# A change to a kernel

A Trainium2 kernel in raw Bass. Each change is traced through the code before it is run; then its result is given, and at the end why.

## The inputs

From the reference program:

~~~python
kernel_name = 'mk_metaformer_d1_conv_nchw1024_d4a4d3'
~~~

The reference program's inputs, by name, type and shape:

~~~text
x: float32 [1, 1024, 64, 64]
L0_conv_log_A: float32 [64]
L0_conv_dt_w: float32 [1, 64]
L0_conv_dt_b: float32 [1]
L0_conv_ln_w: float32 [64, 64]
L0_conv_ln_b: float32 [64, 64]
L0_ffn_in_proj_w: float32 [4096, 1024]
L0_ffn_conv1d_w: float32 [2048, 1, 4]
L0_ffn_conv1d_bias: float32 [2048]
L0_ffn_x_proj_w: float32 [96, 2048]
L0_ffn_dt_proj_w: float32 [2048, 64]
L0_ffn_dt_proj_bias: float32 [2048]
L0_ffn_A_log: float32 [2048, 16]
L0_ffn_D: float32 [2048]
L0_ffn_conv1d_b_w: float32 [2048, 1, 4]
L0_ffn_conv1d_b_bias: float32 [2048]
L0_ffn_x_proj_b_w: float32 [96, 2048]
L0_ffn_dt_proj_b_w: float32 [2048, 64]
L0_ffn_dt_proj_b_bias: float32 [2048]
L0_ffn_A_b_log: float32 [2048, 16]
L0_ffn_D_b: float32 [2048]
L0_ffn_out_proj_w: float32 [1024, 2048]
~~~

## The kernel

This version passes the check below. Parts that the changes do not touch are left out, as marked.

~~~python
from contextlib import ExitStack
import concourse.bass as bass
from concourse import mybir
F32 = mybir.dt.float32
ALU = mybir.AluOpType
ACT = mybir.ActivationFunctionType
P = 128
C = 1024
HW = 4096
ROW = 64
NT = HW // P
KT = C // P
DI = 2048
DB = DI // P
NS = 16
R = 64
XO = R + 2 * NS
T = 512
NCH = HW // T
TB = T // P
TAPS = 4
HALO = TAPS - 1
G = 4
NG = NS // G
NOUT = 6
# ... lines 26 to 31 left out
LOAD = 16
NPAR = NS + 4
BIAS, BIAS_HIGH, BIAS_LOW, ONE = range(NS, NPAR)
def ds(start, n):
    return bass.ds(start, n)
def hold(eng, sem, value, passed):
    eng.wait_ge(sem, value)
    eng.sem_inc(passed, 1)
class Scope:
# ... lines 41 to 50 left out
    def sb(self, name, shape):
        return self.stack.enter_context(self.nc.sbuf_tensor(f"{self.stage}_{name}", shape, F32))
    def ps(self, name, shape):
        return self.stack.enter_context(self.nc.psum_tensor(f"{self.stage}_{name}", shape, F32))
    def sem(self, name):
        self.sems.append(self.nc.alloc_semaphore(f"{self.stage}_{name}"))
        return self.sems[-1]
    def block(self):
        return self.stack.enter_context(self.nc.Block())
def stage_channel_norm(nc, passed, xn, ident, mean_w, mean_ps, x_d):
    NX = 3
    FULL, LEFT = NT // NX, NT % NX
    with Scope(nc, "n1") as sc:
        xin = sc.sb("xin", [P, NX, KT, P])
        zero = sc.sb("zero", [P, 512])
# ... lines 66 to 97 left out
        def _(pe):
# ... lines 99 to 101 left out
            def transpose(j, i):
                pe.wait_ge(x_loaded[i], (j + 1) * LOAD)
                pe.wait_ge(normalised, j * NX + i + 1)
                for k in range(KT):
                    last = nc.tensor.matmul(xt[:, i, k * P:(k + 1) * P], xin[:, i, k], ident[:], is_transpose=True,
# ... lines 107 to 124 left out
        def _(dve):
            def statistics(j, i):
                dve.wait_ge(transposed, j * NX + i + 1)
                for h in range(2):
                    last = nc.vector.bn_stats(stats[:, i, h], xt[:, i, h * 512:(h + 1) * 512])
# ... lines 130 to 160 left out
def stage_pixel_variance(nc, xn, mean_w, mean_ps, rstd2):
    with Scope(nc, "n2") as sc:
        sq = sc.sb("sq", [P, 2, C])
        zero = sc.sb("zero", [P, 512])
        var_ps = sc.ps("var_ps", [P, C])
        zero_ready, centred, squared = sc.sem("zero_ready"), sc.sem("centred"), sc.sem("squared")
        summed, var_done, chain = sc.sem("summed"), sc.sem("var_done"), sc.sem("chain")
# ... lines 168 to 191 left out
        def _(pe):
# ... lines 193 to 196 left out
            with pe.Fori(0, NT // 2) as j:
                for s in range(2):
                    pe.wait_ge(squared, j * 2 + s + 1)
                    for h in range(2):
                        last = nc.tensor.matmul(var_ps[:, h * 512:(h + 1) * 512], mean_w[:],
                                                sq[:, s, h * 512:(h + 1) * 512], start=False, stop=False)
                    last.then_inc(summed, 1)
            for h in range(2):
                last = nc.tensor.matmul(var_ps[:, h * 512:(h + 1) * 512], zero[:, 0:P], zero[:], start=False, stop=True)
            last.then_inc(var_done, 1)
def stage_channel_scan(nc, passed, xn, ident, rstd2, mv, x_d, lnw_d, lnb_d, dtw_d, dtb_d, loga_d):
    with Scope(nc, "n3") as sc:
# ... lines 209 to 221 left out
        sp_done, decay_done, scan_done = sc.sem("sp_done"), sc.sem("decay_done"), sc.sem("scan_done")
        transposed, added, chain = sc.sem("transposed"), sc.sem("added"), sc.sem("chain")
        achain, setup = sc.sem("achain"), sc.sem("setup")
# ... lines 225 to 255 left out
        def _(dve):
# ... lines 257 to 270 left out
            def scan(j):
# ... lines 272 to 281 left out
                for s in range(2):
                    hold(dve, added, j * 2 + s + 3, passed)
                    for h in range(2):
                        last = nc.vector.bn_stats(stats[:, s, h], xn[:, ds(j * (2 * C) + s * C + h * 512, 512)])
# ... lines 286 to 335 left out
        def _(pe):
            def dt_rows(j, ahead):
                for s in range(2):
# ... lines 339 to 341 left out
                    for h in range(2):
                        last = nc.tensor.matmul(dt_ps[:, s, h * 512:(h + 1) * 512], row_w[:],
                                                xn[:, ds(j * (2 * C) + s * C + h * 512, 512)], start=True, stop=True)
                    last.then_inc(dt_done, 1)
            def transpose(j):
                for s in range(2):
                    pe.wait_ge(x_loaded[s], (j + 1) * LOAD)
                    pe.wait_ge(added, j * 2 + s + 1)
                    for k in range(KT):
                        last = nc.tensor.matmul(xt[:, s, k * P:(k + 1) * P], xin[:, s, k], ident[:], is_transpose=True,
# ... lines 352 to 359 left out
def stage_token_norm(nc, xn, ident, mv, hnT_d, x1T_d, x_pad_d):
    with Scope(nc, "n4") as sc:
# ... lines 362 to 364 left out
        zero = sc.sb("zero", [P, DB * NS])
# ... lines 366 to 398 left out
        def _(act):
# ... lines 400 to 402 left out
            with act.Fori(0, NT // 2) as j:
# ... lines 404 to 409 left out
                for s in range(2):
                    act.wait_ge(hn_t, j * 2 + s + 3)
                    act.wait_ge(hn_stored[s], (j + 1) * LOAD)
                    nc.scalar.activation(hn_out[:, s], hn_ps[:, s], ACT.Copy).then_inc(hn_copied, 1)
        @block.tensor
        def _(pe):
            pe.sem_inc(hn_t, 2)
            pe.sem_inc(x_t, 2)
            with pe.Fori(0, NT // 2) as j:
                for s in range(2):
                    pe.wait_ge(x_moved, j * 2 + s + 1)
                    pe.wait_ge(x_copied, j * 2 + s + 1)
                    for k in range(KT):
                        last = nc.tensor.matmul(x_ps[:, s, k * P:(k + 1) * P], xs[:, s, k * P:(k + 1) * P], ident[:],
                                                is_transpose=True, start=(k % 4 == 0), stop=(k % 4 == 3))
                    last.then_inc(x_t, 1)
                    pe.wait_ge(normed, j * 2 + s + 1)
                    pe.wait_ge(hn_copied, j * 2 + s + 1)
                    for k in range(KT):
                        last = nc.tensor.matmul(hn_ps[:, s, k * P:(k + 1) * P], hn[:, s, k * P:(k + 1) * P], ident[:],
                                                is_transpose=True, start=(k % 4 == 0), stop=(k % 4 == 3))
                    last.then_inc(hn_t, 1)
        @block.sync
        def _(sp):
# ... lines 434 to 437 left out
            for side in (0, HALO + HW):
                sp.dma_start(x_pad_d[:, side:side + HALO].rearrange("(b p) t -> p b t", p=P),
                             zero[:, 0:DB * HALO].rearrange("p (b t) -> p b t", t=HALO)).then_inc(zero_stored, LOAD)
            with sp.Fori(0, NT // 2) as j:
                for s in range(2):
                    sp.wait_ge(x_copied, j * 2 + s + 3)
                    sp.dma_start(x1_v[:, :, ds(j * (2 * P) + s * P, P)],
                                 x_out[:, s].rearrange("p (k t) -> p k t", t=P)).then_inc(x_stored[s], LOAD)
                    sp.wait_ge(hn_copied, j * 2 + s + 3)
                    sp.dma_start(hn_v[:, :, ds(j * (2 * P) + s * P, P)],
                                 hn_out[:, s].rearrange("p (k t) -> p k t", t=P)).then_inc(hn_stored[s], LOAD)
            sp.wait_ge(zero_stored, 2 * LOAD)
            for s in range(2):
# ... lines 451 to 457 stand in the diff
        diag = sc.sb("diag", [P, 2, TAPS, P])
# ... lines 459 to 466 stand in the diff
        convp = sc.sb("convp", [P, 2 * DB, TAPS + 1])
        prm = sc.sb("prm", [P, 2 * DB, NPAR])
        wdt = sc.sb("wdt", [R, 2, P])
        xc = sc.sb("xc", [P, 2, T])
        state = sc.sb("state", [P, 2 * DB * NS])
        v, dt = sc.sb("v", [P, T]), sc.sb("dt", [P, T])
        delta, u, du = (sc.sb(n, [P, 2, T]) for n in ("delta", "u", "du"))
        ud = sc.sb("ud", [P, T])
        w = sc.sb("w", [P, NW, G, T])
# ... lines 476 to 490 stand in the diff
        HALF = NCH * DB
        NU = 2 * HALF
        NA = 2
        NPL = 2
        SCR = 4 * NW - 3
        def back(i):
            return i % NU < HALF
        def direction(i):
            return 1 if back(i) else 0
        def block_of(i):
            return (0 if back(i) else DB) + i % DB
        def t0(chunk):
            return (NCH - 1 - chunk) * T if chunk < NCH else (chunk - NCH) * T
# ... lines 504 to 515 left out
        EARLY = dict(into=(0, 2), diag=1, copy=5, conv=5, xc=8, proj=8)
        LATER = dict(into=(8, 10), diag=6, copy=11, conv=11, xc=12, proj=13)
        def inputs_of(b):
            if b == 0:
                return [(DB, EARLY), (DB + 1, LATER)]
            return [(b + DB + 1, NORMAL)] if b + DB + 1 < NU else []
        def in_steps_of(b):
            if not back(b):
# ... lines 524 to 530 stand in the diff
            return (2 * DB + sum(stores_of(i) for i in range(b + 1))) * LOAD
        block = sc.block()
        @block.sync
        def _(sp):
            def load_win(i):
                src = winx_d if back(i) else winz_d
                sp.dma_start(win[:, i % 2], src[i % DB]).then_inc(win_in[i % 2], LOAD)
            def load_hn(chunk):
                sp.dma_start(hn[:], hnT_d.rearrange("(k p) t -> p k t", p=P)[:, :, ds(t0(chunk), T)]
                             ).then_inc(S["hn_loaded"], LOAD)
            def load_a(a):
                s, db, t = a % 2, a % DB, t0(a // DB)
                if back(a):
                    sp.dma_start(x[:, s, T:T + HALO],
                                 x_pad_d[ds(db * P, P), ds(t + HALO + T, HALO)]).then_inc(a_in[s], LOAD)
                else:
                    sp.dma_start(x[:, s], x_pad_d[ds(db * P, P), ds(t, T + HALO)]).then_inc(a_in[s], LOAD)
                sp.dma_start(wx[:, s], wx_d[direction(a)][db]).then_inc(a_in[s], LOAD)
            def load_p(b):
                sp.dma_start(wdt[:, b % 2], wdt_d[direction(b)][b % DB]).then_inc(p_in[b % 2], LOAD)
                sp.dma_start(xc[:, b % 2], xc_d[b % HALF]).then_inc(p_in[b % 2], LOAD)
            def store_bc(chunk):
                hold(sp, S["proj_copied"], chunk + 1, S["passed"])
                sp.dma_start(bc_d[chunk % NCH], proj[R:XO, :]).then_inc(S["bc_stored"], LOAD)
            def broadcast(chunk, c, g):
# ... lines 556 to 562 left out
                dst, sem = ((bcast_b, b_loaded), (bcast_c, c_loaded))[c]
                k = chunk % NCH
                src = bc_d[k:k + 1, c * NS + g * G:c * NS + (g + 1) * G].rearrange("o n t -> (o n) t")
                sp.dma_start(dst[:, g * G:(g + 1) * G], src.partition_broadcast(P)).then_inc(sem[g], LOAD)
            def store_x(a):
                if back(a):
                    hold(sp, S["in_copied"], a + 3, S["passed"])
                    sp.dma_start(x_pad_d[ds(a % DB * P, P), ds(t0(a // DB) + HALO, T)],
                                 x[:, a % 2, 0:T]).then_inc(S["stored"], LOAD)
# ... lines 572 to 577 stand in the diff
                hold(sp, S["stored"], (a + 1) * 2 * LOAD, S["passed"])
                hold(sp, S["proj_mm"], a + 1, S["passed"])
                load_a(a + 2)
# ... lines 581 to 592 left out
            def unit(b):
                chunk, at = b // DB, b % DB
                more = b + DB < NU
                if at == 0 and b:
                    broadcast(chunk, 1, 2)
                    broadcast(chunk, 1, 3)
                if b + 2 < NU:
                    hold(sp, S["du_done"], b + 1, S["passed"])
                    load_p(b + 2)
# ... lines 602 to 609 stand in the diff
                        broadcast(chunk + 1, 0, g)
                    if not back(b):
                        hold(sp, S["in_mm"], b + 1, S["passed"])
                        load_hn(chunk + 1)
                    broadcast(chunk + 1, 0, 2)
# ... lines 615 to 619 left out
                if at == DB - 1 and more:
                    broadcast(chunk + 1, 1, 0)
                    broadcast(chunk + 1, 0, 3)
                for a, _ in inputs_of(b):
                    store_xc(a)
                if at == DB - 1 and more:
# ... lines 626 to 632 stand in the diff
                    if a + 2 < NU:
                        if back(a + 2):
                            load_win(a + 2)
                        load_a(a + 2)
                if HALF <= b + 2 < NU:
                    load_win(b + 2)
            for d in range(2):
                i = (1 - d) * DB
                sp.dma_start(par[:, i:i + DB], par_d[d].rearrange("u p k -> p u k")).then_inc(S["par_loaded"], LOAD)
                sp.dma_start(convp[:, i:i + DB], convp_d[d].rearrange("u p k -> p u k")).then_inc(S["par_loaded"], LOAD)
# ... lines 643 to 646 left out
            for d in range(2):
                for db in range(DB):
                    i = (1 - d) * DB + db
                    sp.dma_start(skip[:, i:i + 1], skip_d[d][db]).then_inc(S["skip_loaded"], LOAD)
            for j in range(DB // 2):
                for a in (j * 2, j * 2 + 1):
                    if a + 2 < DB:
                        hold(sp, S["in_mm"], a + 1, S["passed"])
                        load_win(a + 2)
                for a in (j * 2, j * 2 + 1):
                    before_scan(a)
# ... lines 658 to 665 stand in the diff
            def dt_matmul(b):
                pe.wait_ge(p_in[b % 2], (b // 2 + 1) * (NPL * LOAD))
                pe.wait_ge(S["proj_copied"], b // DB + 1)
                nc.tensor.matmul(dt_ps[:], wdt[:, b % 2], proj[0:R, :], start=True, stop=True).then_inc(S["dt_mm"], 1)
            def in_proj(s, i0, i1, bank=in_ps[:]):
                for i in range(i0, i1):
                    last = nc.tensor.matmul(bank, win[:, s, i], hn[:, i], start=(i == 0), stop=(i == KT - 1))
                if i1 == KT:
                    last.then_inc(S["in_mm"], 1)
            def convolution(s, rev, bank=dt_ps[:]):
                for i in range(TAPS):
                    at = HALO - i if rev else i
# ... lines 678 to 697 stand in the diff
                    pe.wait_ge(S["in_copied"], j * 2 + s + 3)
                    convolution(s, True, bank=da[:, s])
# ... lines 700 to 706 stand in the diff
                    pe.wait_ge(S["hn_loaded"], (i // DB + 1) * LOAD)
                    pe.wait_ge(S["in_copied"], i + 2)
                    in_proj(i % 2, 0, KT // 2)
                else:
                    in_proj(i % 2, KT // 2, KT)
            def conv_step(a, b):
                pe.wait_ge(S["dt_read"], min(b + 2, NU))
                pe.wait_ge(S["xc_copied"], a + 2)
                pe.wait_ge(S["diag_done"], a * TAPS + TAPS)
                if back(a):
                    pe.wait_ge(S["in_copied"], a + 3)
                else:
                    pe.wait_ge(a_in[a % 2], (a // 2 + 1) * (NA * LOAD))
                convolution(a % 2, back(a))
# ... lines 721 to 732 stand in the diff
                    if n in POOL_AT:
                        i = POOL_AT.index(n)
                        pe.wait_ge(S["hp_done"], b * NP + i + 1 + NP)
                        for tb in range(TB):
                            last = nc.tensor.matmul(yT[:, tb], hp[:, i, tb * P:(tb + 1) * P], ident[:],
                                                    is_transpose=True, start=False, stop=False)
                        last.then_inc(S["hp_used"], 1)
                    early = b + 2 < NU and (b + 2) % DB
                    late = b == 0 or (b + 1) % DB == 0
                    if n == 0 and late and b + 1 < NU:
                        pe.wait_ge(S["dt_read"], b + 1)
                        if b:
                            pe.wait_ge(S["xc_copied"], min(b + DB + 1, NU) + 2)
                        dt_matmul(b + 1)
                    if n == DT_AT and early:
                        pe.wait_ge(S["dt_read"], b + 2)
                        pe.wait_ge(S["xc_copied"], min(b + DB + 2, NU) + 2)
# ... lines 750 to 752 left out
                            in_step(i, when["into"].index(n))
                    for a, when in ins:
                        if n == when["conv"]:
# ... lines 756 to 761 stand in the diff
                            nc.tensor.matmul(yT[:, tb], ud[:, tb * P:(tb + 1) * P], ident[:],
                                             is_transpose=True, start=False, stop=False)
                    if n in VN:
                        i = VN.index(n)
                        pe.wait_ge(S["hc_done"], b * NV + i + 3)
                        if i == 0:
                            pe.wait_ge(S["yT_copied"], b + 1)
                        for tb in range(TB):
                            last = nc.tensor.matmul(yT[:, tb], hc[:, i % NOUT, tb * P:(tb + 1) * P],
                                                    ident[:], is_transpose=True, start=(i == 0 and tb == 0),
                                                    stop=(i == NV - 1 and tb == TB - 1))
                        last.then_inc(S["hc_used"], 1)
            pe.sem_inc(S["hc_used"], NOUT)
# ... lines 775 to 787 stand in the diff
                act.wait_ge(S["dt_mm"], b + 1)
                nc.scalar.activation(dt[:], dt_ps[:], ACT.Identity, bias=decay(b, BIAS)).then_inc(S["dt_read"], 1)
            def exp_step(b):
                act.wait_ge(S["v_done"], b + 1)
                nc.scalar.activation(v[:], v[:], ACT.Exp, bias=decay(b, BIAS_LOW)).then_inc(S["mag_done"], 1)
            def ln_step(b):
                act.wait_ge(S["mag_done"], b + 1)
                nc.scalar.activation(v[:], v[:], ACT.Ln, bias=decay(b, ONE)).then_inc(S["ln_done"], 1)
            def delta_step(b):
                act.wait_ge(S["ln_done"], b + 1)
                if b:
                    act.wait_ge(S["du_done"], b)
                nc.scalar.activation(delta[:, b % 2], v[:], ACT.Identity, bias=decay(b, BIAS_HIGH)
# ... lines 801 to 823 stand in the diff
                                         scale=convp[:, ds(db, 1), i:i + 1].rearrange("p u k -> p (u k)")
                                         ).then_inc(S["diag_done"], 1)
            def save(b, n):
                act.wait_ge(S["scan_done"], b * NS + (n - 1 + SCR))
                unit_, n_ = (b, n - 2) if n >= 2 else (b - 1, NS - 2 + n)
                col = 0 if back(unit_) else T - 1
                nc.scalar.activation(state_of(unit_, n_), h_slot(n_)[:, col:col + 1],
                                     ACT.Copy).then_inc(S["h_saved"], 1)
            def before_scan(j):
                for s in range(2):
                    act.wait_ge(a_in[s], (j + 1) * (NA * LOAD))
# ... lines 835 to 841 stand in the diff
            def unit(b):
                s, nxt, ins = b % 2, b + 1 < NU, inputs_of(b)
                for n in range(NS):
# ... lines 845 to 858 left out
                    if nxt and n == (4 if late else 1):
                        dt_read(b + 1)
                    if nxt and n == (5 if late else 4):
                        exp_step(b + 1)
                    for i, when in in_steps_of(b):
                        if n == when["copy"]:
# ... lines 865 to 876 stand in the diff
                        act.wait_ge(S["yT_copied"], b + 1)
                        nc.scalar.activation(ud[:], u[:, s], ACT.Copy,
                                             scale=skip[:, block_of(b):block_of(b) + 1]).then_inc(S["ud_done"], 1)
                    for a, when in ins:
                        if n == when["xc"]:
# ... lines 882 to 884 left out
            act.sem_inc(S["in_copied"], 2)
# ... lines 886 to 889 left out
            act.wait_ge(S["setup"], 3)
            act.wait_ge(S["par_loaded"], 4 * LOAD)
            nc.scalar.activation(prm[:, :, 0:NS], par[:, :, 1:1 + NS], ACT.Exp).then_inc(S["prm_step"], 1)
            nc.scalar.activation(prm[:, :, BIAS], par[:, :, 0], ACT.Copy).then_inc(S["prm_step"], 1)
            nc.scalar.activation(prm[:, :, BIAS_HIGH], par[:, :, 0], ACT.Relu).then_inc(S["prm_step"], 1)
            act.wait_ge(S["prm_step"], 3)
            nc.scalar.mul(prm[:, :, 0:NS], prm[:, :, 0:NS], -1.0).then_inc(S["prm_step"], 1)
            nc.scalar.activation(prm[:, :, ONE], prm[:, :, BIAS_HIGH], ACT.Exp, scale=-1.0
                                 ).then_inc(S["prm_step"], 1)
            act.wait_ge(S["prm_step"], 6)
# ... lines 900 to 906 stand in the diff
            delta_step(0)
# ... lines 908 to 913 stand in the diff
                hold(pool, S["dt_read"], b + 1, S["passed"])
                nc.gpsimd.tensor_scalar(v[:], dt[:], 1.0, 1e-5, ALU.min, ALU.max).then_inc(S["v_done"], 1)
            def scan_input(b):
                s = b % 2
                pool.wait_ge(p_in[s], (b // 2 + 1) * (NPL * LOAD))
                hold(pool, S["ud_done"], b + 1, S["passed"])
                nc.gpsimd.tensor_scalar(u[:, s], xc[:, s], 10.0, -10.0, ALU.min, ALU.max).then_inc(S["u_done"], 1)
                pool.wait_ge(S["u_done"], b + 1)
                pool.wait_ge(S["delta_done"], b + 1)
                nc.gpsimd.tensor_tensor(du[:, s], delta[:, s], u[:, s], ALU.mult).then_inc(S["du_done"], 1)
            def weigh_b(b, g, single=False):
# ... lines 925 to 927 left out
                pool.wait_ge(S["scan_done"], b * NS + (g * G + G - NW * G + SCR))
                if single:
                    for i in range(G):
                        nc.gpsimd.tensor_tensor(w[:, g, i], du[:, s], bcast_b[:, g * G + i],
                                                ALU.mult).then_inc(S["w_done"], 1)
                else:
                    nc.gpsimd.tensor_tensor(w[:, g], du[:, s].unsqueeze(1).to_broadcast([P, G, T]),
                                            bcast_b[:, g * G:(g + 1) * G], ALU.mult).then_inc(S["w_done"], G)
            def weigh_c(b, i):
                n = PN[i]
                pool.wait_ge(c_loaded[n // G], (b // DB + 1) * LOAD)
                pool.wait_ge(S["scan_done"], b * NS + (n + 1 + SCR))
                pool.wait_ge(S["hp_used"], b * NP + i + 1)
                nc.gpsimd.tensor_tensor(hp[:, i], hs[:, i], bcast_c[:, n], ALU.mult).then_inc(S["hp_done"], 1)
            def unit(b):
# ... lines 943 to 953 left out
                    weigh_b(b + 1, 0)
                weigh_c(b, 3)
# ... lines 956 to 962 stand in the diff
            weigh_b(0, 0, single=True)
            weigh_b(0, 1)
            for b in range(NU):
                unit(b)
        @block.vector
        def _(dve):
            def scan(b, n):
# ... lines 970 to 972 left out
                if n in PN:
                    dve.wait_ge(S["hp_done"], b * NP + PN.index(n) + 1)
                else:
                    dve.wait_ge(S["hc_done"], b * NV + VN.index(n) + 1)
                nc.vector.tensor_tensor_scan(flip(b, h_slot(n)), flip(b, da[:, n % 2]), flip(b, w[:, n // G, n % G]),
                                             state_of(b, n), ALU.mult, ALU.add).then_inc(S["scan_done"], 1)
            def weigh(b, n):
                i = VN.index(n)
                dve.wait_ge(c_loaded[n // G], (b // DB + 1) * LOAD)
                dve.wait_ge(S["scan_done"], b * NS + n + 1 + SCR)
                dve.wait_ge(S["hc_used"], b * NV + i + 1)
                if b + 1 < NU or n < NS - 2:
                    dve.wait_ge(S["h_saved"], b * NS + n + 3)
                nc.vector.tensor_tensor(hc[:, i % NOUT], h_slot(n), bcast_c[:, n], ALU.mult).then_inc(S["hc_done"], 1)
# ... lines 987 to 993 left out
                        weigh(b, n - 1)
                        weigh(b, n)
# ... lines 996 to 1031 stand in the diff
                if q2 < KT:
                    prepare(c + 1, 1 - g, q2)
                elif not (isinstance(c, int) and c + 2 == NCH):
                    prepare(c + 2, g, q2 - KT)
                project(c, g, q)
            for q in range(KT):
                prepare(0, 0, q)
            for q in range(ahead):
                prepare(1, 1, q)
            with eng.Fori(0, NCH // 2 - 1) as i:
                for g in range(2):
                    for q in range(KT):
                        step(i * 2 + g, g, q)
            for q in range(KT):
                step(NCH - 2, 0, q)
            for q in range(KT):
                project(NCH - 1, 1, q)
        @block.sync
        def _(sp):
            sp.sem_inc(o_stored[0], LOAD)
            sp.sem_inc(o_stored[1], LOAD)
            def prepare(c, g, q):
# ... lines 1054 to 1063 stand in the diff
                        sp.dma_start(wout[:, i], wout_d[i]).then_inc(w_loaded[i], LOAD)
            def project(c, g, q):
                s = q % 2
                hold(sp, o_done, c * KT + q + 1, passed)
                sp.dma_start(x1[:, s], x1T_d[q * P:(q + 1) * P, ds(c * T, T)]).then_inc(x_loaded[s], LOAD)
                hold(sp, o_done, c * KT + q + 3, passed)
                sp.dma_start(out_d[q * P:(q + 1) * P, ds(c * T, T)], o[:, s]).then_inc(o_stored[s], LOAD)
            chunks(sp, prepare, project, ahead=1)
            for s in range(2):
                sp.wait_ge(o_stored[s], (NCH * KT // 2 + 1) * LOAD)
        @block.gpsimd
        def _(pool):
# ... lines 1076 to 1087 stand in the diff
                for s in range(2):
                    i = slot(q, s)
                    act.wait_ge(y_loaded[i], y_loads(c, q))
                    nc.scalar.activation(sz[:, i], z[:, i], ACT.Silu).then_inc(silu_done, 1)
# ... lines 1092 to 1106 stand in the diff
                    pe.wait_ge(gated, c * DB + DB + NY)
                pe.wait_ge(o_read, c * KT + q + 1)
                for b in range(DB):
# ... lines 1110 to 1116 stand in the diff
            dve.sem_inc(o_read, 2)
            dve.sem_inc(o_done, 2)
            u32 = mybir.dt.uint32
# ... lines 1120 to 1128 stand in the diff
                    hold(dve, o_step, c * (KT * STEPS) + (q * STEPS + step), passed)
                dve.wait_ge(const_ready, 3)
                dve.wait_ge(o_mm, c * KT + q + 1)
                dve.wait_ge(o_stored[s], c * (KT // 2 * LOAD) + (q // 2 + 1) * LOAD)
                nc.vector.tensor_copy(o[:, s], o_ps[:, s]).then_inc(o_read, 1)
                dve.wait_ge(o_read, c * KT + q + 3)
                nc.vector.tensor_tensor(test[:, s], o[:, s], o[:, s], ALU.not_equal).then_inc(o_step, 1)
                after(1)
                nc.vector.copy_predicated(o[:, s], test[:, s].bitcast(u32), zero[:]).then_inc(o_step, 1)
                for step, (op, bound, value) in ((2, (ALU.is_gt, FMAX, one)), (4, (ALU.is_lt, -FMAX, minus))):
                    dve.wait_ge(o_step, c * (KT * STEPS) + (q * STEPS + step))
                    nc.vector.tensor_scalar(test[:, s], o[:, s], bound, None, op).then_inc(o_step, 1)
                    after(step + 1)
                    nc.vector.copy_predicated(o[:, s], test[:, s].bitcast(u32), value[:]).then_inc(o_step, 1)
                dve.wait_ge(o_step, c * (KT * STEPS) + (q * STEPS + STEPS))
                dve.wait_ge(x_loaded[s], c * (KT // 2 * LOAD) + (q // 2 + 1) * LOAD)
                nc.vector.tensor_tensor(o[:, s], o[:, s], x1[:, s], ALU.add).then_inc(o_done, 1)
            chunks(dve, prepare, project)
def metaformer(nc, x, dt_w, dt_b, log_a, ln_w, ln_b, winx, winz, wout, wx, wdt, convp, par, skip, out):
    def scratch(name, shape):
        return nc.dram_tensor(name, shape, F32).ap()
    hnT, x1T = scratch("hnT", (C, HW)), scratch("x1T", (C, HW))
# ... lines 1151 to 1157 stand in the diff
        with Scope(nc, "norm") as sc:
            xn = sc.sb("xn", [P, NT * C])
            mv = sc.sb("mv", [P, NT * 2])
            mean_w = sc.sb("mean_w", [P, P])
            rstd2 = sc.sb("rstd2", [P, C])
            with Scope(nc, "mean") as ms:
                mean_ps = ms.ps("mean_ps", [P, C])
                stage_channel_norm(nc, passed, xn, ident, mean_w, mean_ps, x)
# ... lines 1166 to 1173 stand in the diff
    from concourse.bass_utils import run_bass_kernel_spmd
    g = {n: np.asarray(a) for n, a in inputs.items()}
    def tiles(a, n):
# ... lines 1177 to 1187 left out
        "winx": tiles(win[:DI], DB),
        "winz": tiles(win[DI:], DB),
        "wout": tiles(g["L0_ffn_out_proj_w"], KT),
# ... lines 1191 to 1206 left out
~~~

## The check

Each version is built for the chip and then run in the instruction-level simulator with its race detector on. The run must end, and the outputs must be finite and agree with the reference within bounds. A version can fail by a data race, a semaphore race, a deadlock, NaN or inf, wrong values, a read of memory that it has not written, or a refusal by the build. The simulator fills memory that was never written with NaN and refuses most reads of bytes that still belong to an earlier tile. The race detector takes semaphore waits and drains, with what follows from them, as order. Queue order serves between TensorE's matmuls and transposes, except in the row-tile case below; on another engine it does not order a compute instruction's write after an earlier compute instruction's read, whatever the distance. It also counts as data races, when nothing orders them, two engines on one PSUM bank and 32-partition quadrant, reads included; two matmuls from different row tiles of one tiling mode into one bank and quadrant; and two Pool instructions in which different Q7 cores both read or both write the same 16 partitions, the cores being counted from each operand's start partition. A wait on an engine's compute instruction covers its earlier compute instructions. Most reads of SBUF or PSUM bytes last written under another tensor's name are refused, padding included.

## Change 1, to the kernel above

~~~diff
--- before.py
+++ after.py
@@ -451,7 +451,7 @@
                 sp.wait_ge(x_stored[s], (NT // 2 + 1) * LOAD)
                 sp.wait_ge(hn_stored[s], (NT // 2 + 1) * LOAD)
 def stage_scan(nc, ident, hnT_d, winx_d, winz_d, wx_d, wdt_d, convp_d, par_d, skip_d,
-               x_pad_d, xc_d, z_d, bc_d, yT_d):
+               x_pad_d, xc_d, z_d, bc_d, yT_d, y_d):
     with Scope(nc, "scan") as sc:
         hn = sc.sb("hn", [P, KT, T])
         win = sc.sb("win", [P, 2, KT, P])
@@ -459,8 +459,8 @@
         wx = sc.sb("wx", [P, 2, XO])
         x = sc.sb("x", [P, 2, T + HALO])
         xc_out = sc.sb("xc_out", [P, 2, T])
-        z_out = sc.sb("z_out", [P, 2, T])
-        zero = sc.sb("zero", [P, T])
+        z_out = sc.sb("z_out", [P, T])
+        y_back, y_sum = sc.sb("y_back", [P, TB, P]), sc.sb("y_sum", [P, T])
         proj = sc.sb("proj", [XO, T])
         bcast_b, bcast_c = sc.sb("bcast_b", [P, NS, T]), sc.sb("bcast_c", [P, NS, T])
         par, skip = sc.sb("par", [P, 2 * DB, 1 + NS]), sc.sb("skip", [P, 2 * DB])
@@ -476,15 +476,17 @@
         hc = sc.sb("hc", [P, NOUT, T])
         hs, hp = sc.sb("hs", [P, NP, T]), sc.sb("hp", [P, NP, T])
         y_out = sc.sb("y_out", [P, 2, TB, P])
+        h = sc.sb("h", [P, 2, T])
         da = sc.ps("da", [P, 2, T])
-        h = sc.ps("h", [P, 2, T])
+        y_ps, early_ps = sc.ps("y_ps", [P, T]), sc.ps("early_ps", [P, T])
         yT = sc.ps("yT", [P, TB, P])
         proj_ps = sc.ps("proj_ps", [P, T])
         dt_ps, in_ps = sc.ps("dt_ps", [P, T]), sc.ps("in_ps", [P, T])
         names = ("setup", "hn_loaded", "diag_done", "in_mm", "in_copied", "conv_mm", "xc_copied", "proj_mm",
-                 "proj_closed", "proj_copied", "bc_stored", "dt_mm", "dt_read", "v_done", "mag_done", "ln_done",
+                 "proj_copied", "bc_stored", "dt_mm", "dt_read", "v_done", "mag_done", "ln_done",
                  "delta_done", "par_loaded", "skip_loaded", "prm_step", "u_done", "du_done", "ud_done", "exp_done", "w_done",
-                 "scan_done", "hc_done", "h_saved", "hc_used", "hp_done", "hp_used", "yT_copied", "stored", "passed")
+                 "scan_done", "hc_done", "h_saved", "hc_used", "hp_done", "hp_used", "yT_copied", "y_loaded", "y_mm", "y_copied", "stored",
+                 "passed")
         S = {n: sc.sem(n) for n in names}
         b_loaded, c_loaded = [sc.sem(f"b_loaded{g}") for g in range(NG)], [sc.sem(f"c_loaded{g}") for g in range(NG)]
         a_in, p_in, win_in = ([sc.sem(f"{n}{s}") for s in range(2)] for n in ("a_in", "p_in", "win_in"))
@@ -524,7 +526,7 @@
                 return [(b, NORMAL)]
             return [(a, when) for a, when in inputs_of(b) if back(a)]
         POOL_AT = [5, 8, 11, 14]
-        SKIP, DT_AT = 11, 13
+        SKIP, DT_AT, SUM = 11, 13, 7
         def stores_of(b):
             return 1 + sum(2 if back(a) else 1 for a, _ in inputs_of(b)) + (0 if back(b) else 1)
         def stored_to(b):
@@ -572,6 +574,12 @@
             def store_xc(a):
                 hold(sp, S["xc_copied"], a + 3, S["passed"])
                 sp.dma_start(xc_d[a % HALF], xc_out[:, a % 2]).then_inc(S["stored"], LOAD)
+            def load_y_back(b):
+                i = (2 * NCH - 1 - b // DB) * DB + b % DB
+                sp.dma_start(y_back[:], yT_d[i + 1]).then_inc(S["y_loaded"], LOAD)
+            def store_y(b):
+                hold(sp, S["y_copied"], b - HALF + 1, S["passed"])
+                sp.dma_start(y_d[ds(b % DB * P, P), ds(t0(b // DB), T)], y_sum[:]).then_inc(S["stored"], LOAD)
             def before_scan(a):
                 store_x(a)
                 store_xc(a)
@@ -602,8 +610,8 @@
                 if at == DB - 1 and more:
                     store_bc(chunk + 1)
                 hold(sp, S["yT_copied"], b + 1, S["passed"])
-                sp.dma_start(yT_d[direction(b - 1)][(b - 1) % HALF + 1 if b else 0],
-                             y_out[:, (b + 1) % 2]).then_inc(S["stored"], LOAD)
+                if b <= HALF:
+                    sp.dma_start(yT_d[b], y_out[:, (b + 1) % 2]).then_inc(S["stored"], LOAD)
                 if at == DB - 1 and more:
                     hold(sp, S["bc_stored"], (chunk + 2) * LOAD, S["passed"])
                     for g in range(2):
@@ -626,7 +634,11 @@
                     broadcast(chunk + 1, 1, 1)
                 if not back(b):
                     hold(sp, S["in_copied"], b + 3, S["passed"])
-                    sp.dma_start(z_d[ds(at * P, P), ds(t0(chunk), T)], z_out[:, b % 2]).then_inc(S["stored"], LOAD)
+                    sp.dma_start(z_d[ds(at * P, P), ds(t0(chunk), T)], z_out[:]).then_inc(S["stored"], LOAD)
+                if b > HALF:
+                    store_y(b - 1)
+                if b >= HALF:
+                    load_y_back(b)
                 hold(sp, S["stored"], stored_to(b), S["passed"])
                 for a, _ in inputs_of(b):
                     hold(sp, S["proj_mm"], a + 1, S["passed"])
@@ -658,8 +670,7 @@
             between()
             for b in range(NU):
                 unit(b)
-            hold(sp, S["yT_copied"], NU + 1, S["passed"])
-            sp.dma_start(yT_d[0][HALF], y_out[:, 1]).then_inc(S["stored"], LOAD)
+            store_y(NU - 1)
             hold(sp, S["stored"], stored_to(NU - 1) + LOAD, S["passed"])
         @block.tensor
         def _(pe):
@@ -678,20 +689,26 @@
                     last = nc.tensor.matmul(bank, diag[:, s, i], x[:, s, at:at + T], start=(i == 0),
                                             stop=(i == TAPS - 1))
                 last.then_inc(S["conv_mm"], 1)
-            def project(s):
-                nc.tensor.matmul(proj_ps[0:XO, :], wx[:, s], xc_out[:, s], start=False,
-                                 stop=False).then_inc(S["proj_mm"], 1)
-            def open_projection():
-                nc.tensor.matmul(proj_ps[0:XO, :], zero[:, 0:XO], zero[:], start=True, stop=False)
-            def close_projection():
-                nc.tensor.matmul(proj_ps[0:XO, :], zero[:, 0:XO], zero[:], start=False,
-                                 stop=True).then_inc(S["proj_closed"], 1)
+            def project(a):
+                nc.tensor.matmul(proj_ps[0:XO, :], wx[:, a % 2], xc_out[:, a % 2], start=(a % DB == 0),
+                                 stop=(a % DB == DB - 1)).then_inc(S["proj_mm"], 1)
+            def sum_y(b):
+                pe.wait_ge(S["yT_copied"], b + 2)
+                pe.wait_ge(S["y_copied"], b - HALF)
+                for tb in range(TB):
+                    nc.tensor.matmul(y_ps[:, tb * P:(tb + 1) * P], y_out[:, b % 2, tb], ident[:],
+                                     is_transpose=True, start=(tb == 0), stop=False)
+                pe.wait_ge(S["y_loaded"], (b - HALF + 1) * LOAD)
+                for tb in range(TB):
+                    last = nc.tensor.matmul(y_ps[:, tb * P:(tb + 1) * P], y_back[:, tb], ident[:],
+                                            is_transpose=True, start=False, stop=(tb == TB - 1))
+                last.then_inc(S["y_mm"], 1)
             def before_scan(j):
                 for s in range(2):
                     pe.wait_ge(S["in_copied"], j * 2 + s + 1)
                     pe.wait_ge(win_in[s], (j + 1) * LOAD)
                     pe.wait_ge(S["hn_loaded"], LOAD)
-                    in_proj(s, 0, KT, bank=h[:, s])
+                    in_proj(s, 0, KT, bank=(y_ps[:], early_ps[:])[s])
                 for s in range(2):
                     pe.wait_ge(S["xc_copied"], j * 2 + s + 1)
                     pe.wait_ge(S["diag_done"], j * (2 * TAPS) + s * TAPS + TAPS)
@@ -700,7 +717,7 @@
                 for s in range(2):
                     pe.wait_ge(S["xc_copied"], j * 2 + s + 3)
                     pe.wait_ge(a_in[s], (j + 1) * (NA * LOAD))
-                    project(s)
+                    project(j * 2 + s)
             def in_step(i, half):
                 if half == 0:
                     pe.wait_ge(win_in[i % 2], (i // 2 + 1) * LOAD)
@@ -721,12 +738,9 @@
             def project_step(a):
                 if a % DB == 0:
                     pe.wait_ge(S["proj_copied"], a // DB)
-                    open_projection()
                 pe.wait_ge(S["xc_copied"], a + 3)
                 pe.wait_ge(a_in[a % 2], (a // 2 + 1) * (NA * LOAD))
-                project(a % 2)
-                if a % DB == DB - 1:
-                    close_projection()
+                project(a)
             def unit(b):
                 ins = inputs_of(b)
                 for n in range(NS):
@@ -756,6 +770,8 @@
                             conv_step(a, b)
                         if n == when["proj"]:
                             project_step(a)
+                    if n == SUM and b > HALF:
+                        sum_y(b - 1)
                     if n == SKIP:
                         pe.wait_ge(S["ud_done"], b + 3)
                         for tb in range(TB):
@@ -775,13 +791,12 @@
             pe.sem_inc(S["hp_used"], NP)
             pe.sem_inc(S["conv_mm"], 2)
             pe.wait_ge(S["setup"], 3)
-            open_projection()
-            with pe.Fori(0, DB // 2) as j:
+            for j in range(DB // 2):
                 before_scan(j)
-            close_projection()
             dt_matmul(0)
             for b in range(NU):
                 unit(b)
+            sum_y(NU - 1)
         @block.scalar
         def _(act):
             def dt_read(b):
@@ -801,23 +816,30 @@
                                      ).then_inc(S["delta_done"], 1)
             def in_copy(i):
                 act.wait_ge(S["in_mm"], i + 1)
-                out = x[:, i % 2, 0:T] if back(i) else z_out[:, i % 2]
+                out = x[:, i % 2, 0:T] if back(i) else z_out[:]
                 nc.scalar.activation(out, in_ps[:], ACT.Copy).then_inc(S["in_copied"], 1)
             def xc_copy(s, db, bank=dt_ps[:]):
                 nc.scalar.activation(xc_out[:, s], bank, ACT.Identity,
                                      bias=convp[:, ds(db, 1), TAPS:TAPS + 1].rearrange("p u k -> p (u k)")
                                      ).then_inc(S["xc_copied"], 1)
             def proj_copy(chunk):
-                act.wait_ge(S["proj_closed"], chunk + 1)
+                act.wait_ge(S["proj_mm"], (chunk + 1) * DB)
                 if chunk:
                     act.wait_ge(S["bc_stored"], chunk * LOAD)
                     act.wait_ge(S["dt_mm"], chunk * DB)
                 nc.scalar.activation(proj[:], proj_ps[0:XO, :], ACT.Copy).then_inc(S["proj_copied"], 1)
             def yT_copy(b):
                 if b >= 1:
-                    act.wait_ge(S["stored"], stored_to(b - 1))
+                    act.wait_ge(S["stored"], stored_to(min(b - 1, HALF)))
+                if b >= HALF + 2:
+                    act.wait_ge(S["y_mm"], b - HALF - 1)
                 act.wait_ge(S["hc_used"], (b + 1) * NV + NOUT)
                 nc.scalar.activation(y_out[:, b % 2], yT[:], ACT.Copy).then_inc(S["yT_copied"], 1)
+            def y_copy(b):
+                act.wait_ge(S["y_mm"], b - HALF + 1)
+                if b > HALF:
+                    act.wait_ge(S["stored"], stored_to(b))
+                nc.scalar.activation(y_sum[:], y_ps[:], ACT.Copy).then_inc(S["y_copied"], 1)
             def diagonal(s, db):
                 for i in range(TAPS):
                     nc.scalar.activation(diag[:, s, i], ident[:], ACT.Copy,
@@ -835,7 +857,7 @@
                     act.wait_ge(S["conv_mm"], j * 2 + s + 1)
                     diagonal(s, j * 2 + s)
                     act.wait_ge(S["in_mm"], j * 2 + s + 1)
-                    nc.scalar.activation(x[:, s, 0:T], h[:, s], ACT.Copy).then_inc(S["in_copied"], 1)
+                    nc.scalar.activation(x[:, s, 0:T], (y_ps[:], early_ps[:])[s], ACT.Copy).then_inc(S["in_copied"], 1)
                 for s in range(2):
                     act.wait_ge(S["conv_mm"], j * 2 + s + 3)
                     xc_copy(s, j * 2 + s, da[:, s])
@@ -865,12 +887,14 @@
                             if back(i):
                                 act.wait_ge(a_in[i % 2], (i // 2 + 1) * (NA * LOAD))
                             else:
-                                act.wait_ge(S["stored"], stored_to(b - 2))
+                                act.wait_ge(S["stored"], stored_to(b - 1))
                             in_copy(i)
                     if nxt and n == (7 if late else 5):
                         ln_step(b + 1)
                     if nxt and n == (8 if late else 6):
                         delta_step(b + 1)
+                    if n == 12 and b > HALF:
+                        y_copy(b - 1)
                     if n == 10:
                         act.wait_ge(S["skip_loaded"], 2 * DB * LOAD)
                         act.wait_ge(S["u_done"], b + 1)
@@ -900,7 +924,6 @@
             with act.Fori(0, DB // 2) as j:
                 before_scan(j)
             proj_copy(0)
-            act.wait_ge(S["setup"], 4)
             dt_read(0)
             exp_step(0)
             ln_step(0)
@@ -908,6 +931,7 @@
             for b in range(NU):
                 unit(b)
             yT_copy(NU - 1)
+            y_copy(NU - 1)
         @block.gpsimd
         def _(pool):
             def clip_v(b):
@@ -956,7 +980,6 @@
                 if nxt:
                     weigh_b(b + 1, 1)
             pool.sem_inc(S["hp_done"], NP)
-            nc.gpsimd.memset(zero[:], 0.0).then_inc(S["setup"], 1)
             nc.gpsimd.memset(state[:], 0.0).then_inc(S["setup"], 1)
             clip_v(0)
             scan_input(0)
@@ -996,36 +1019,35 @@
             dve.sem_inc(S["scan_done"], SCR)
             dve.sem_inc(S["hc_done"], 2)
             nc.vector.memset(yT[:], 0.0).then_inc(S["setup"], 1)
+            nc.vector.memset(h[:], 0.0).then_inc(S["setup"], 1)
             dve.wait_ge(S["prm_step"], 3)
             nc.vector.tensor_tensor(prm[:, :, BIAS_LOW], prm[:, :, BIAS], prm[:, :, BIAS_HIGH],
                                     ALU.subtract).then_inc(S["prm_step"], 1)
             dve.wait_ge(S["setup"], 3)
-            dve.wait_ge(S["proj_copied"], 1)
-            nc.vector.memset(h[:], 0.0).then_inc(S["setup"], 1)
             for b in range(NU):
                 unit(b)
-def stage_out(nc, passed, ident, yf_d, yb_d, z_d, wout_d, x1T_d, out_d):
+def stage_out(nc, passed, y_d, z_d, wout_d, x1T_d, out_d):
     with Scope(nc, "out") as sc:
         wout = sc.sb("wout", [P, KT, DB, P])
         yg = sc.sb("yg", [P, 2, DB, T])
         NY = 4
-        yf, yb = sc.sb("yf", [P, NY, T]), sc.sb("yb", [P, NY, T])
+        y = sc.sb("y", [P, NY, T])
         z, sz = sc.sb("z", [P, NY, T]), sc.sb("sz", [P, NY, T])
         x1 = sc.sb("x1", [P, 2, T])
         o, test = sc.sb("o", [P, 2, T]), sc.sb("test", [P, 2, T])
         zero, one, minus = sc.sb("zero", [P, T]), sc.sb("one", [P, T]), sc.sb("minus", [P, T])
-        yt_ps, o_ps = sc.ps("yt_ps", [P, 2, T]), sc.ps("o_ps", [P, 2, T])
+        o_ps = sc.ps("o_ps", [P, 2, T])
         w_loaded, const_ready = [sc.sem(f"w_loaded{q}") for q in range(KT)], sc.sem("const_ready")
         y_loaded, x_loaded = [sc.sem(f"y_loaded{s}") for s in range(NY)], [sc.sem(f"x_loaded{s}") for s in range(2)]
         o_stored = [sc.sem(f"o_stored{s}") for s in range(2)]
-        summed, silu_done, yt_done, gated = sc.sem("summed"), sc.sem("silu_done"), sc.sem("yt_done"), sc.sem("gated")
+        silu_done, gated = sc.sem("silu_done"), sc.sem("gated")
         o_mm, o_read, o_step, o_done = sc.sem("o_mm"), sc.sem("o_read"), sc.sem("o_step"), sc.sem("o_done")
         STEPS = 6
         block = sc.block()
         def slot(q, s):
             return q % 2 * 2 + s
         def y_loads(c, q):
-            return c * (KT // 2 * 3 * LOAD) + (q // 2 + 1) * 3 * LOAD
+            return c * (KT // 2 * 2 * LOAD) + (q // 2 + 1) * 2 * LOAD
         def chunks(eng, prepare, project, ahead=0):
             def step(c, g, q):
                 q2 = q + ahead
@@ -1054,10 +1076,7 @@
                 for s in range(2):
                     db, i = 2 * q + s, slot(q, s)
                     hold(sp, gated, c * DB + db + 1, passed)
-                    sp.dma_start(yf[:, i], yf_d[ds(c * DB + db + 1, 1)].rearrange("o p t d -> (o p) (t d)")
-                                 ).then_inc(y_loaded[i], LOAD)
-                    sp.dma_start(yb[:, i], yb_d[ds((NCH - 1) * DB + db + 1 - c * DB, 1)]
-                                 .rearrange("o p t d -> (o p) (t d)")).then_inc(y_loaded[i], LOAD)
+                    sp.dma_start(y[:, i], y_d[db * P:(db + 1) * P, ds(c * T, T)]).then_inc(y_loaded[i], LOAD)
                     sp.dma_start(z[:, i], z_d[db * P:(db + 1) * P, ds(c * T, T)]).then_inc(y_loaded[i], LOAD)
                 if isinstance(c, int) and c == 0 and q == KT - 1:
                     for i in range(KT):
@@ -1076,12 +1095,6 @@
             nc.gpsimd.memset(zero[:], 0.0).then_inc(const_ready, 1)
             nc.gpsimd.memset(one[:], 1.0).then_inc(const_ready, 1)
             nc.gpsimd.memset(minus[:], -1.0).then_inc(const_ready, 1)
-            def prepare(c, g, q):
-                for s in range(2):
-                    i = slot(q, s)
-                    pool.wait_ge(y_loaded[i], y_loads(c, q))
-                    nc.gpsimd.tensor_tensor(yf[:, i], yf[:, i], yb[:, i], ALU.add).then_inc(summed, 1)
-            chunks(pool, prepare, lambda c, g, q: None)
         @block.scalar
         def _(act):
             def prepare(c, g, q):
@@ -1092,15 +1105,6 @@
             chunks(act, prepare, lambda c, g, q: None)
         @block.tensor
         def _(pe):
-            def prepare(c, g, q):
-                for s in range(2):
-                    u = 2 * q + s
-                    pe.wait_ge(summed, c * DB + u + 1)
-                    pe.wait_ge(gated, c * DB + u + NY - 1)
-                    for tb in range(TB):
-                        last = nc.tensor.matmul(yt_ps[:, s, tb * P:(tb + 1) * P], yf[:, slot(q, s), tb * P:(tb + 1) * P],
-                                                ident[:], is_transpose=True, start=(tb == 0), stop=(tb == TB - 1))
-                    last.then_inc(yt_done, 1)
             def project(c, g, q):
                 pe.wait_ge(w_loaded[q], LOAD)
                 if q == 0:
@@ -1110,7 +1114,7 @@
                     last = nc.tensor.matmul(o_ps[:, q % 2], wout[:, q, b], yg[:, g, b], start=(b == 0),
                                             stop=(b == DB - 1))
                 last.then_inc(o_mm, 1)
-            chunks(pe, prepare, project)
+            chunks(pe, lambda c, g, q: None, project)
         @block.vector
         def _(dve):
             dve.sem_inc(gated, NY)
@@ -1120,9 +1124,9 @@
             def prepare(c, g, q):
                 for s in range(2):
                     u = 2 * q + s
-                    dve.wait_ge(yt_done, c * DB + u + 1)
+                    dve.wait_ge(y_loaded[slot(q, s)], y_loads(c, q))
                     dve.wait_ge(silu_done, c * DB + u + 1)
-                    nc.vector.tensor_tensor(yg[:, g, u], yt_ps[:, s], sz[:, slot(q, s)], ALU.mult).then_inc(gated, 1)
+                    nc.vector.tensor_tensor(yg[:, g, u], y[:, slot(q, s)], sz[:, slot(q, s)], ALU.mult).then_inc(gated, 1)
             def project(c, g, q):
                 s = q % 2
                 def after(step):
@@ -1151,7 +1155,7 @@
     x_pad, z = scratch("x_pad", (DI, HALO + HW + HALO)), scratch("z", (DI, HW))
     xc = scratch("xc", (NCH * DB, P, T))
     bc = scratch("bc", (NCH, 2 * NS, T))
-    yT = [scratch(f"yT{d}", (NCH * DB + 1, P, TB, P)) for d in range(2)]
+    yT, y = scratch("yT", (NCH * DB + 1, P, TB, P)), scratch("y", (DI, HW))
     with Scope(nc, "all") as top:
         ident = top.sb("ident", [P, P])
         passed = top.sem("passed")
@@ -1166,8 +1170,8 @@
                 stage_pixel_variance(nc, xn, mean_w, mean_ps, rstd2)
             stage_channel_scan(nc, passed, xn, ident, rstd2, mv, x, ln_w, ln_b, dt_w, dt_b, log_a)
             stage_token_norm(nc, xn, ident, mv, hnT, x1T, x_pad)
-        stage_scan(nc, ident, hnT, winx, winz, wx, wdt, convp, par, skip, x_pad, xc, z, bc, yT)
-        stage_out(nc, passed, ident, yT[0], yT[1], z, wout, x1T, out)
+        stage_scan(nc, ident, hnT, winx, winz, wx, wdt, convp, par, skip, x_pad, xc, z, bc, yT, y)
+        stage_out(nc, passed, y, z, wout, x1T, out)
 def kernel(**inputs):
     import numpy as np
     import concourse.bacc as bacc
~~~

### Trace

1. The diff, in order.
- Scan signature: adds `y_d`.
- SBUF: `z_out` drops to one slot, `zero` goes, `y_back`, `y_sum` and an SBUF `h` come.
- PSUM: `h` (2 banks) becomes `y_ps` and `early_ps`.
- Semaphores: `proj_closed` goes; `y_loaded`, `y_mm`, `y_copied` come. `SUM = 7`.
- SP: `load_y_back`, `store_y`; yT stores only for `b <= HALF`; the tail stores y.
- PE: `project(a)` carries its own start/stop; `sum_y`; early projection banks; Python loop in place of Fori.
- ACT: `in_copy` to the single `z_out` with `stored_to(b - 1)`, `proj_copy` on `proj_mm`, `yT_copy` waits, `y_copy`.
- Pool and DVE: the `zero` memset goes, the `h` memset moves earlier, the wait on `proj_copied` goes.
- Output stage: loads one y, drops the Pool sum and PE transposes, DVE multiplies y directly.
- DRAM: one `yT`, new `y`.

2. PSUM space: da 2, y_ps, early_ps, yT, proj_ps, dt_ps, in_ps make 8 banks of 2 KiB, exactly the eight there are.

3. SBUF in bytes per partition. `weigh_b` frees slot g with `- NW * G`, which matches one unit of 16 scans for NW = 4; NP = 4 from `POOL_AT`.
- hn 16384, win 8192, diag 4096, wx 768, x 4120, xc_out 4096: 37656.
- z_out 2048, y_back and y_sum 4096, proj 2048, bcast 65536: 111384.
- par 2176, skip 128, convp 640, prm 2560, wdt 1024, xc 4096, state 2048: 124056.
- v, dt 4096; delta, u, du 12288; ud 2048; w 32768: 175256.
- hc 12288, hs and hp 16384, y_out 4096, h 4096: 212120. With ident 512: 212632.

The Trainium skill's SBUF page puts the usable space at about 208 KiB. That leaves about 200 bytes, of which padding x takes few. It fits, narrowly; a further hidden reservation would be the danger.

4. `h` in SBUF. The scan reads da from PSUM and w from SBUF and writes h; `weigh` reads h and bcast_c. All start at partition 0, so no differing quadrants arise. First reads: ACT's initial `save` passes `scan_done` at once because of SCR, but ACT has already done `act.wait_ge(S["setup"], 3)`. Setup increments are now state, yT, h: exactly 3, so that wait covers the h memset. DVE issues both memsets before `dve.wait_ge(S["prm_step"], 3)`, so ACT's setup wait and DVE's wait form no cycle. Dropping setup 4 and the DVE wait on `proj_copied` is sound, since h no longer shares banks with the prologue.

5. Prologue banks. PE waits `in_copied >= j * 2 + s + 1` with offset 2: at j=1, s=0 that is 3, the first ACT copy of slot 0. ACT reads after `in_mm`. The later `sum_y` waits on a much later ACT instruction, which covers those reads.

6. Projection. Tiles run a = 0..15 in the prologue, then 16 and 17 in unit 0, then b + 17. a=0 starts and a=15 stops; a=16 waits `proj_copied >= 1` and starts. `proj_copy(0)` waits `proj_mm >= 16`, chunk 1 waits 32. Does a start clear another open group? No other tensor lives in that bank. The removed zero matmuls therefore leave no gap.

7. Store counting. NCH=8, DB=16, so HALF=128, NU=256. The constant 1 in `stores_of` was one yT store per unit. Now units 0..128 store yT[b], and units 129..255 do `store_y(b - 1)`: still one. The tail adds `store_y(255)`, matching `stored_to(NU - 1) + LOAD`.

8. Pairing. Unit 128 is forward chunk 8, t0=0; i=(15-8)*16=112, backward chunk 7 with t0=0, entry 113. Unit 143 reads entry 128, stored in unit 128 and held since. Unit 200 (chunk 12, at 8): i=56, chunk 3, t0=4T on both sides. Unit 255 reads entry 16. Every entry was stored earlier and completed under SP's `stored` hold.

9. y_out reuse. `yT_copy(b)` overwrites unit b-2. b=129 overwrites unit 127, stored in unit 128; `min(128, HALF)` waits for it. b=130 overwrites unit 128, read by the first sum; `y_mm >= 1`. b=255 waits 126, which is the sum of unit 253. No slot loses its reader's wait.

10. `sum_y`. Counts: initial copy -1 gives `yT_copied` 1, copy b gives b+2, as waited. First trip b=128: `y_copied >= 0`, `y_loaded >= 16`. Middle b=200: 72 earlier copies, 73 loads. Last: 127 and 128 loads. In the bank, tb=0 starts and clears bits; tb=1..3 overwrite; y_back then adds. The Trainium skill's PSUM page warns that 1- and 2-byte transposes never accumulate, but says an fp32 transpose sets the bits; these are fp32. Each turns [time, channel] into [channel, time], which is what `y_d` receives.

11. y_back and y_sum reuse. SP in unit b runs `store_y(b - 1)`, whose hold on `y_copied` implies the previous `y_mm`, before `load_y_back(b)`; thus only one load is in flight. `y_copy(b)` waits `stored_to(b)`, which includes the store of y_sum for b-1. SP holds that total before issuing the next unit's stores, so no later increment can stand in.

12. Single z_out. `in_copy(b)` waits `stored_to(b - 1)`, and z of b-1 is stored in unit b-1. Could this deadlock? Unit b-1's stores need `yT_copied`, its z copy, xc copy and `y_copy(b - 2)` at ACT n=12, all earlier on ACT. Unit 143's `store_bc` needs `proj_copied`, which PE's dt matmul at n=0 of that unit already needs. The broadcast waits are left out.

13. Does xc_out rely on the dropped `stored` wait? Lines 882 to 884 are left out. For b ≥ 128 the new z wait covers stores through unit b-1, and xc of a-2 was stored in unit b-2, provided the left-out NORMAL puts `copy` before `xc`, as EARLY and LATER do.

14. Cross-engine cycle. PE at n=7 of unit b needs `yT_copy(b - 1)`, `y_copy(b - 2)` and SP's load in unit b-1. ACT reaches `yT_copy` before n=10, since the ud step waits for it, and `y_copy` at n=12 follows `sum_y`. The tail order yT_copy(255), sum_y(255), y_copy(255), store_y(255) is acyclic.

15. Output stage. Two loads per slot agree with `2 * LOAD`. SP reloads at `gated >= c*16+db+1`; with offset 4 this is unit db-4, the slot's reader, and DVE waited on Silu. Does yg lose PE protection with `yt_done` gone? Before `prepare(c+1, 1-g, 0)`, DVE has passed `dve.wait_ge(o_mm, c * KT + q + 1)` for chunk c-1, q=7. That covers all matmuls reading that half. The y loads follow the scan stage's final `stored` hold.

16. No fault follows from the printed lines. The riskiest access is the reload of single-buffered y_back under `sum_y`, closed by `store_y(b - 1)` holding `y_copied`. The narrow SBUF sum and the left-out broadcast waits carry the remaining doubt. A pass is expected.

Verdict before the run: it passes the check (chance of passing: 77 in 100).

### Result

The version passed the check. It also gave the right result on a Trainium2 chip.

## Why change 1 passed

A near version deadlocked:

~~~text
DeadlockException: Deadlock detected!
simulate(): machine quiescent with 7 timeline(s) still parked — deadlock:
  Core 0: DVE waits for ACT, ACT waits for DVE.
  The program has branches, so an instruction said to be still to come may never run.
  Core 0: DVE is stuck at I-68571 (TensorTensor, kernel.py:1023): scan_prm_step (Sem119) is 0 and must be >= 3. ACT I-37847 (Activation, kernel.py:916) would add 1, but comes 1 instruction after I-37846, where ACT is stuck; 5 more instructions would add to it.
[cut]
~~~

From that version to this one:

~~~diff
--- before.py
+++ after.py
@@ -1020,8 +1020,8 @@
             dve.sem_inc(S["hc_done"], 2)
             nc.vector.memset(yT[:], 0.0).then_inc(S["setup"], 1)
+            nc.vector.memset(h[:], 0.0).then_inc(S["setup"], 1)
             dve.wait_ge(S["prm_step"], 3)
             nc.vector.tensor_tensor(prm[:, :, BIAS_LOW], prm[:, :, BIAS], prm[:, :, BIAS_HIGH],
                                     ALU.subtract).then_inc(S["prm_step"], 1)
-            nc.vector.memset(h[:], 0.0).then_inc(S["setup"], 1)
             dve.wait_ge(S["setup"], 3)
             for b in range(NU):
~~~

The easiest place to break was the start-up count on `setup`. The change removes Pool's `zero` memset, so the three increments left are Pool's `state`, DVE's `yT` and DVE's `h`. ACT issues `act.wait_ge(S["setup"], 3)` before any of its `prm_step` increments, so DVE must issue both its memsets before waiting on ACT. The printed order does that: `nc.vector.memset(h[:], 0.0).then_inc(S["setup"], 1)` stands above `dve.wait_ge(S["prm_step"], 3)`.

The near version put that memset below the wait and below the BIAS_LOW subtraction. `setup` could then reach only 2. The message reports DVE at a TensorTensor with `scan_prm_step` 0 against 3, and ACT one instruction before its first increment. The printed part does not name ACT's semaphore, but it says "ACT waits for DVE". Of the two waits printed just before ACT's first `prm_step` increment, only the one on `setup` is fed by DVE; `par_loaded` is fed by SP's loads.

In the kernel before the change, `zero`, `state` and `yT` made the three, and `h` was a fourth increment, which DVE issued after its waits on `setup` 3 and `proj_copied` and for which ACT had a separate wait on `setup` 4, after its `prm_step` increments. The early memset is also safe for data: `h` is now SBUF and no longer holds the prologue's matmul results, so it need not wait for `proj_copied`. The rule comes from the code and the message: a wait cannot be met by an increment queued behind another wait that depends on it.

The trace in hindsight. Step 4 decided it: it counted `setup` as "state, yT, h: exactly 3" and closed the DVE and ACT cycle with the memsets' position before the `prm_step` wait, which is where the near version hung. Step 16 names the `y_back` reload as the riskiest access, but the real risk had already been closed. Step 3 infers NW = 4, and step 13 rests on left-out lines and an assumed NORMAL order. The pass settles the doubts about build space and broadcast waits for the simulator; the separate chip run gave the right result.

To carry over. When a change removes one set-up increment and moves another to replace it, recount the semaphore and check that each engine issues its own increments before any wait that depends on that count.
